# A change to a kernel

A Trainium2 kernel in Tile for eight cores. Each change is traced through the code before it is run; then its result is given, and at the end why.

## The inputs

From the reference program:

~~~python
kernel_name = 'mk_seq_preln_d2_jaxref_r8_9781be'
~~~

The reference program's inputs, by name, type and shape, before any split over the cores:

~~~text
L0_attn_x: bfloat16 [8, 256, 128]
L0_attn_Wqa: bfloat16 [128, 64]
L0_attn_Wqb: bfloat16 [64, 128]
L0_attn_Wkva: bfloat16 [128, 32]
L0_attn_Wkvb: bfloat16 [32, 64]
L0_attn_Wout: bfloat16 [128, 128]
L0_attn_bout: bfloat16 [128]
L0_ffn_W1: bfloat16 [8, 128, 512]
L0_ffn_b1: bfloat16 [8, 512]
L0_ffn_W2: bfloat16 [8, 512, 128]
L0_ffn_b2: bfloat16 [8, 128]
L0_ffn_gate_W: bfloat16 [128, 8]
L0_ffn_shared_W: bfloat16 [128, 128]
L0_ffn_shared_b: bfloat16 [128]
L0_ffn_gamma: bfloat16 [128]
L0_ffn_beta: bfloat16 [128]
L1_attn_norm_w: bfloat16 [128]
L1_attn_Wq: bfloat16 [128, 128]
L1_attn_Wk: bfloat16 [128, 128]
L1_attn_Wv: bfloat16 [128, 128]
L1_attn_Wo: bfloat16 [128, 128]
L1_attn_Wu: bfloat16 [128, 128]
L1_ffn_gate_w: bfloat16 [128, 8]
L1_ffn_gate_b: bfloat16 [8]
L1_ffn_w1: bfloat16 [8, 128, 512]
L1_ffn_b1: bfloat16 [8, 512]
L1_ffn_w2: bfloat16 [8, 512, 128]
L1_ffn_b2: bfloat16 [8, 128]
~~~

## The kernel

This version passes the check below. Parts that the changes do not touch are left out, as marked.

~~~python
import numpy as np
import ml_dtypes
from contextlib import ExitStack
import concourse.bass as bass
import concourse.tile as tile
from concourse import mybir
F32 = mybir.dt.float32
BF = mybir.dt.bfloat16
ALU = mybir.AluOpType
AF = mybir.ActivationFunctionType
AX = mybir.AxisListType
P = 128
def input_shard_spec():
    return {"L0_attn_x": (("core_a", "core_b", "hbm"), None, None)}
def _const_bf():
    i = np.arange(P)
    maskq = np.where(i[None, :] > i[:, None], -30000.0, 0.0)
    same = (i[:, None] // 32) == (i[None, :] // 32)
# ... lines 19 to 23 left out
    perm = np.zeros((P, 2, 2, P))
# ... lines 25 to 50 left out
def kernel(tc, ins, outs):
    nc = tc.nc
    V, S, G, T, SY = nc.vector, nc.scalar, nc.gpsimd, nc.tensor, nc.sync
# ... lines 54 to 57 left out
    cb_d = nc.inline_tensor(cb_np, name="cbf")
# ... lines 59 to 62 left out
    with tc.tile_pool(name="sb", bufs=1) as sb, tc.tile_pool(name="wk", bufs=2) as wk, es:
        made = {}
        def st(shape, dt, name):
            if name not in made:
                made[name] = sb.tile(shape, dt, name=name)
            return made[name]
# ... lines 69 to 73 left out
        def phase(**tags):
            close_phase()
            ph_["n"] += 1
            ph_["stack"] = ExitStack()
            ph_["ps"] = ph_["stack"].enter_context(
                tc.tile_pool(name=f"ps{ph_['n']}", bufs=1, space=bass.MemoryType.PSUM, reuse_waits="tile"))
            ph_["tags"] = tags
        def bank(name, tag="b", dt=F32):
            return ph_["ps"].tile([P, 512 if dt == F32 else 1024], dt, name=name, tag=tag, bufs=ph_["tags"][tag])
        es.enter_context(tc.manual_schedule(engines={ET.Activation, ET.PE, ET.DVE}))
        es.callback(close_phase)
        phase(b=8)
# ... lines 86 to 99 left out
        f0_gate = st([P, 8], BF, "f0_gate")
# ... lines 101 to 106 left out
        rows = st([1, 128 + 8], BF, "rows")
        SY.dma_start(out=rows[:, 0:128], in_=ins["L0_ffn_shared_b"][:].unsqueeze(0))
        SY.dma_start(out=rows[:, 128:136], in_=ins["L1_ffn_gate_b"][:].unsqueeze(0))
        W1, W2, B2 = [], [], []
# ... lines 111 to 115 left out
        lw = st([P, 5, P], BF, "lw")
        nw = st([P, 1], BF, "nw")
        gb = st([P, 2, P], BF, "gb")
        def load_ffn(l, n1, n2, nb2):
            SY.dma_start(out=B2[l][:], in_=ins[nb2][:, :])
            for h in range(2):
                e = slice(4 * h, 4 * h + 4)
                SY.dma_start(out=W1[l][:, e, :], in_=ins[n1][e].rearrange("e d f -> d e f"))
# ... lines 124 to 128 left out
        for i, k in enumerate(["Wq", "Wk", "Wv", "Wo", "Wu"]):
            SY.dma_start(out=lw[:, i, :], in_=ins["L1_attn_" + k][:, :])
        SY.dma_start(out=nw[:], in_=ins["L1_attn_norm_w"][:].unsqueeze(1))
        f1_gate = st([P, 8], BF, "f1_gate")
        SY.dma_start(out=f1_gate[:], in_=ins["L1_ffn_gate_w"][:, :])
# ... lines 134 to 140 left out
        G.memset(onesb[:], 1.0)
        ones = onesb[0:1, :]
        identt = st([P, P], BF, "identt")
        G.affine_select(out=identt[:], in_=onesb[:], pattern=[[-1, P]], compare_op=ALU.is_equal, fill=0.0,
                        base=0, channel_multiplier=1)
        ident = identt[:]
        keep = st([P, P], BF, "keep")
# ... lines 148 to 153 left out
        S.preload_act_table_set("natural_log_exp_and_others")
        def stats_a(x, i, name):
            mv = st([P, 2, 2], F32, name + "mv")
            b6 = wk.tile([P, 6], F32, name=f"{name}b6{i}", tag="b6", bufs=4)
            V.bn_stats(out=b6[:], in_=x[:, i, :])
            V.bn_aggr(out=mv[:, i, :], in_=b6[:])
            return mv
        def rsqrt(mv, i, name, scale=1.0, bias=None):
            rs = st([P, 2], F32, name + "rs")
            ln_ = wk.tile([P, 1], F32, name=f"{name}ln{i}", tag="ln_", bufs=4)
            S.activation(out=ln_[:], in_=mv[:, i, 1:2], func=AF.Ln, scale=scale, bias=eps5 if bias is None else bias)
            S.activation(out=rs[:, i:i + 1], in_=ln_[:], func=AF.Exp, scale=-0.5)
            return rs
        def warm(n, tag="b"):
            ph_["w"] = ph_.get("w", 0) + 1
            d = bank(f"warm{ph_['w']}", tag)
            for _ in range(n):
                T.matmul(d[:], lhsT=ident, rhs=W1[0][:, 0, :], start=True, stop=True, skip_group_check=True)
        def transposes(name, srcs, tag="b"):
            pt = bank(name, tag, BF)
            for k, s_ in enumerate(srcs):
                T.transpose(out=pt[:, k * P:(k + 1) * P], in_=s_, identity=ident)
            return pt
        qb = st([P, 2, 16, 32], BF, "qb")
        kb = st([P, 2, 4, 32], BF, "kb")
        wc = st([96, 352], BF, "wc")
        vau = st([P, 2, 4, 9], BF, "vau")
        V.memset(wc[:], 0.0)
        V.memset(qb[:], 0.0)
        G.memset(kb[:], 0.0)
        G.memset(kb[:, :, :, 24:25], 1.0)
# ... lines 185 to 190 stand in the diff
        S.copy(out=xT[:], in_=pxt[:, 0:256])
        pw = bank("pw")
        T.matmul(pw[:, 0:96], lhsT=ident, rhs=wa[:], start=True, stop=False)
        T.matmul(pw[:, 0:96], lhsT=negj[:], rhs=wa[:], start=False, stop=True)
        wah = st([P, 96], BF, "wah")
# ... lines 196 to 201 left out
        G.tensor_copy(out=qd, in_=q4)
        G.tensor_copy(out=wc[64:96, 128:160].rearrange("p (g d) -> p g d", g=4), in_=k4[:, :, :, 0])
        G.tensor_copy(out=wc[64:96, 320:352].rearrange("p (g d) -> p g d", g=4), in_=k4[:, :, :, 1])
        V.tensor_copy(out=wah[:], in_=pw[:, 0:96])
        V.tensor_copy(out=qsd[:, :, :, 0::2], in_=q4[:, :, :, 1::2])
        V.tensor_tensor(out=wal[:], in0=pw[:, 0:96], in1=wah[:], op=ALU.subtract)
        V.tensor_copy(out=qsd[:, :, :, 1::2], in_=q4[:, :, :, 0::2])
        V.tensor_copy(out=ksd[:, :, 0::2], in_=k4[:, :, 1::2, 0])
        V.tensor_copy(out=ksd[:, :, 1::2], in_=k4[:, :, 0::2, 0])
        pqa = bank("pqa")
# ... lines 212 to 217 left out
        V.tensor_copy(out=qah[:], in_=pqa[0:96, 0:256])
        V.tensor_tensor(out=qal[:], in0=pqa[0:96, 0:256], in1=qah[:], op=ALU.subtract)
# ... lines 220 to 223 left out
        for i in range(2):
            V.tensor_scalar(out=cst[:, i, :], in0=cf[:, 16 * i:16 * i + 16], scalar1=rs0[:, i:i + 1], scalar2=None, op0=ALU.mult)
        for i in range(2):
            pq = bank(f"pq{i}")
            pqs.append(pq)
            T.matmul(pq[:, 0:352], lhsT=qah[:, i * P:(i + 1) * P], rhs=wc[:], start=True, stop=False)
            T.matmul(pq[:, 0:352], lhsT=qal[:, i * P:(i + 1) * P], rhs=wc[:], start=False, stop=True)
        def rope_mul(i):
            V.tensor_tensor(
                out=rot[:, i].rearrange("p c (h d) -> p c h d", d=8),
                in0=pqs[i][:, 0:320].rearrange("p (c h d) -> p c h d", c=2, d=8),
                in1=cst[:, i, :].rearrange("p (c d) -> p c d", c=2).unsqueeze(2).to_broadcast([P, 2, 20, 8]),
                op=ALU.mult)
        def rope_add(i):
            V.tensor_tensor(out=rr[:, i], in0=rot[:, i, 0, :], in1=rot[:, i, 1, :], op=ALU.add)
            rq = rr[:, i, 0:128].rearrange("p (h d) -> p h d", d=8)
            rk = rr[:, i, 128:160].rearrange("p (h d) -> p h d", d=8)
            S.copy(out=kb[:, i, :, 0:16].rearrange("p h (c d) -> p h c d", c=2),
                   in_=rk.unsqueeze(2).to_broadcast([P, 4, 2, 8]))
            S.copy(out=qb[:, i, :, 0:24].rearrange("p h (c d) -> p h c d", c=3)[:, :, 0::2, :],
                   in_=rq.unsqueeze(2).to_broadcast([P, 16, 2, 8]))
            S.activation(out=vau[:, i, :, 0:8], in_=pqs[i][:, 320:352].rearrange("p (g d) -> p g d", g=4),
                         func=AF.Copy, scale=rs0[:, i:i + 1])
            return rq, rk
        def low_terms(i, rq, rk):
            V.tensor_tensor(out=kb[:, i, :, 16:24], in0=rk, in1=kb[:, i, :, 0:8], op=ALU.subtract)
            V.tensor_tensor(out=qb[:, i, :, 8:16], in0=rq, in1=qb[:, i, :, 0:8], op=ALU.subtract)
# ... lines 251 to 258 left out
        def q_transpose(name, with_k):
            pts = [bank(f"{name}{jj}", "b", BF) for jj in range(2)]
            pkt = bank(name + "k", "b", BF) if with_k else None
            for i in range(2):
                if with_k:
                    T.transpose(out=pkt[:, i * P:(i + 1) * P], in_=kb[:, i].rearrange("p g c -> p (g c)"), identity=ident)
                for j in range(4):
                    T.transpose(out=pts[j // 2][:, (j % 2) * 256 + i * P:(j % 2) * 256 + (i + 1) * P],
                                in_=qb[:, i, 4 * j:4 * j + 4, :].rearrange("p g c -> p (g c)"), identity=ident)
            if with_k:
                V.tensor_copy(out=kT[:], in_=pkt[:, 0:256])
            for jj in range(2):
                (S.copy if jj else V.tensor_copy)(
                    out=qT[:, 2 * jj:2 * jj + 2], in_=pts[jj][:, 0:512].rearrange("p (j t) -> p j t", j=2))
        q_transpose("qTp", True)
        xp = st([P, 2, P], F32, "xp")
        for i in range(2):
            G.tensor_tensor(out=xp[:, i, :], in0=x0[:, i, :], in1=boutb[:], op=ALU.add)
        x1 = st([P, 2, P], F32, "x1")
        flag = st([1, 1], mybir.dt.int32, "flag")
        def attn0(check):
            phase(po=2, s=6)
            pos = [bank(f"po{i}", "po") for i in range(2)]
            o_ps = [po[:, 0:144].rearrange("p (h d) -> p h d", d=9) for po in pos]
            units = [(p, g) for p in range(3) for g in range(4)]
            pTs, masks = {}, {}
            def scores(u):
                p, g = u
                s2 = bank(f"s{p}{g}", "s")
                r = slice(32 * g, 32 * g + 32)
# ... lines 289 to 293 left out
                pT = pTs[u] = wk.tile([P, 512], BF, name=f"pT{p}{g}", tag="pT", bufs=12)
                S.activation(out=pT[:], in_=s2[:], func=AF.Exp, scale=float(8 ** -0.5))
                if p < 2:
                    v_ = pT[:].rearrange("p (j i t) -> p j i t", j=2, i=2)[:, :, 0, :]
                else:
                    v_ = pT[:].rearrange("p (j t) -> p j t", j=4)
# ... lines 300 to 306 stand in the diff
                first = u == (0, 0)
                for jj in range(2 if p < 2 else 4):
                    h = 4 * g + jj + (2 * p if p < 2 else 0)
                    if p < 2:
                        b = 2 * jj * P
                        T.matmul(o_ps[0][:, h, :], lhsT=pT[:, b:b + P], rhs=vau[:, 0, g, :],
                                 start=first and jj == 0, stop=True, skip_group_check=True)
                        T.matmul(o_ps[1][:, h, :], lhsT=pT[:, b + P:b + 256], rhs=vau[:, 0, g, :],
                                 start=first and jj == 0, stop=False, skip_group_check=True)
                    else:
# ... lines 317 to 334 stand in the diff
                px[i] = bank(f"px{i}", "s")
                T.matmul(px[i][:, 0:P], lhsT=oT[:, i, :], rhs=wout[:], start=True, stop=True)
            def residual(i):
                V.tensor_tensor(out=x1[:, i, :], in0=px[i][:, 0:P], in1=xp[:, i, :], op=ALU.add)
            U = units
            for k in range(6):
                scores(U[k])
            for k in range(0, 12, 2):
                mask(U[k])
                if k == 8:
                    finish(0)
                mask(U[k + 1])
# ... lines 347 to 349 left out
                    scores(U[k + 6])
                    scores(U[k + 7])
                if k == 8:
                    project(0)
            residual(0)
# ... lines 355 to 362 stand in the diff
            ok = st([P, 2, 32], F32, "ok")
            rs_ = rsum[:].rearrange("p i h -> p (i h)")
            V.tensor_scalar(out=ok[:, 0], in0=rs_, scalar1=1e-30, scalar2=None, op0=ALU.is_gt)
# ... lines 366 to 374 stand in the diff
            maskb = c_("maskq").unsqueeze(1).to_broadcast([P, 4, P])
            for kind, (qi, ki) in enumerate([(0, 0), (1, 1), (1, 0)]):
                for g in range(4):
                    sc = bank(f"sc{kind}{g}")
                    r = slice(32 * g, 32 * g + 24)
                    o = sc[:].rearrange("p (j k) -> p j k", j=4)
                    if kind < 2:
                        T.matmul(o, lhsT=ident, rhs=maskb, start=True, stop=False, skip_group_check=True)
                    for j in range(4):
                        T.matmul(o[:, j, :], lhsT=qT[r, j, qi * P:(qi + 1) * P], rhs=kT[r, ki * P:(ki + 1) * P],
                                 start=(kind == 2), stop=True, skip_group_check=True)
                    V.tensor_reduce(out=mx[:, kind, g, :], in_=o, axis=AX.X, op=ALU.max)
            qb4 = qb[:].rearrange("p i (j g) c -> p i g j c", g=4)
            V.tensor_scalar(out=qb4[:, 0, :, :, 24], in0=mx[:, 0], scalar1=-1.0, scalar2=None, op0=ALU.mult)
            V.tensor_tensor(out=mx[:, 1], in0=mx[:, 1], in1=mx[:, 2], op=ALU.max)
# ... lines 390 to 396 stand in the diff
            hT = st([P, 256], BF, f"hT{l}")
            hlT = st([P, 256], BF, f"hlT{l}")
            rs = st([P, 2], F32, f"f{l}rs")
            def evict(dst, pt, i):
                if l == 0:
                    V.tensor_copy(out=dst[:, i * P:(i + 1) * P], in_=pt[:, 0:P])
                else:
                    V.tensor_copy(out=dst[:].rearrange("p (q m) -> p q m", q=2)[:, :, 64 * i:64 * i + 64],
                                  in_=pt[:, 0:P].rearrange("p (m q) -> p q m", q=2))
            def norm(i):
                m_, r_ = mv[:, i, 0:1], rs[:, i:i + 1]
                V.tensor_scalar(out=hh[:, i, :], in0=x[:, i, :], scalar1=m_, scalar2=r_, op0=ALU.subtract, op1=ALU.mult)
                G.tensor_scalar(out=hf[:, i, :], in0=x[:, i, :], scalar1=m_, scalar2=r_, op0=ALU.subtract, op1=ALU.mult)
                G.tensor_tensor(out=hl[:, i, :], in0=hf[:, i, :], in1=hh[:, i, :], op=ALU.subtract)
# ... lines 411 to 417 stand in the diff
                S.preload_act_table_set("gelu_and_others")
            evict(hT, transposes(f"ph{l}0", [hh[:, 0, :]], "y"), 0)
            norm(1)
# ... lines 421 to 460 stand in the diff
                py = bank(f"py{l}{e}{i}", "y")
                for c in range(4):
                    T.matmul(py[:, 0:P], lhsT=hs[c // 2][:, c % 2, i * P:(i + 1) * P], rhs=W2[l][:, e, c, :],
# ... lines 464 to 486 stand in the diff
                    pb1 = bank("pb1", "h", BF)
                    for l in range(2):
# ... lines 489 to 534 stand in the diff
            for i in range(2):
                rs = rsqrt(mv, i, "o")
            def scaled(i):
                V.scalar_tensor_tensor(out=x2[:, i], in0=acc[:, i], scalar=mv[:, i, 0:1], in1=gb[:, 0, :],
                                       op0=ALU.subtract, op1=ALU.mult)
            def added(i):
                V.scalar_tensor_tensor(out=x2[:, i], in0=x2[:, i], scalar=rs[:, i:i + 1], in1=x1b[:, i],
                                       op0=ALU.mult, op1=ALU.add)
            return x2, scaled, added
# ... lines 544 to 556 stand in the diff
            mv = stats_a(x2, 0, "c")
            added(1)
            stats_a(x2, 1, "c")
            for i in range(2):
                rx = rsqrt(mv, i, "cx", 1.0 + 1e-6, eps11)
            for i in range(2):
                rz = rsqrt(mv, i, "c")
            pts = []
# ... lines 565 to 576 stand in the diff
            va2 = st([P, 2, 16, 9], BF, "va2")
# ... lines 578 to 584 stand in the diff
                exs.append(ex)
# ... lines 586 to 614 stand in the diff
                    if n < 4:
                        m = 32 * (n + 1)
                        T.matmul(o, lhsT=pqk[0:m, 0, 128:256], rhs=vflat[0][0:m], start=True, stop=True)
                    else:
# ... lines 619 to 666 stand in the diff
                                   scalar=float(128 ** -0.5), in1=cf[:, 32:50].rearrange("p (i n) -> p i n", i=2)[:, :, 0:8],
                                   op0=ALU.mult, op1=ALU.add)
            lm = st([P, 2], F32, "lm")
# ... lines 670 to 684 stand in the diff
                G.tensor_tensor(out=xg[:, i], in0=z[:, i], in1=x2[:, i], op=ALU.add)
            gT = st([8, 256], BF, "gT")
            ao = st([P, 2, P], BF, "ao")
            aoT = st([P, 2, P], BF, "aoT")
# ... lines 689 to 722 stand in the diff
                             rhs=gT[:, i * P:(i + 1) * P], start=True, stop=True)
                S.copy(out=pgs[:, a:b, :].rearrange("p n t -> p (n t)"), in_=pG[:, 0:(b - a) * P])
                return i, a, b
# ... lines 726 to 776 stand in the diff
        rv = nc.values_load(flag[0:1, 0:1], min_val=0, max_val=P)
        with tc.If(rv < P):
            row_max()
            ffn1(*attn1(*ffn0(*attn0(False), False)))
            close_phase()
        every = st([P, 8, 256], BF, "every")
        with tc.collective(replica_groups=[list(range(8))], shared_outs=[every[:]], sems=1) as cc:
            (recv,) = cc.sems
            inc = cc.remote_dma_broadcast_einops(every[:], mine[:].rearrange("p i d -> p (i d)"), remote_sem=recv,
                                                 repeat="R p f -> S p R f")
            cc.wait_inc(recv, inc, acquire=[every[:]])
        SY.dma_start(out=out.rearrange("b (p q) d -> p b (q d)", q=2), in_=every[:])
~~~

## The check

Each version is built for the chip and then run in the instruction-level simulator with its race detector on. The run must end, and the outputs must be finite and agree with the reference within bounds. A version can fail by a data race, a semaphore race, a deadlock, NaN or inf, wrong values, a read of memory that it has not written, or a refusal by the build. The simulator fills memory that was never written with NaN and refuses most reads of bytes that still belong to an earlier tile. Tile gives a tile its slot at its first write; tiles of one tag take their slots in the order in which the code first writes them, while other ready work may be reordered; a deadlock over slots is found when the kernel is built.

## Change 1, to the kernel above

~~~diff
--- before.py
+++ after.py
@@ -185,6 +185,9 @@
         G.memset(vau[:], 1.0)
         G.affine_select(out=keep[:], in_=onesb[:], pattern=[[1, P]], compare_op=ALU.is_ge, fill=0.0,
                         base=0, channel_multiplier=-1)
+        keep64 = st([P, 64], BF, "keep64")
+        for h in range(2):
+            G.tensor_copy(out=keep64[64 * h:64 * h + 64, :], in_=keep[64 * h:64 * h + 64, 64 * h:64 * h + 64])
         pxt = transposes("pxt", [x0[:, 0, :], x0[:, 1, :]])
         xT = st([P, 256], BF, "xT")
         mv0 = [stats_a(x0, i, "a") for i in range(2)][0]
@@ -300,7 +303,11 @@
                 masks[u] = (v_, 2 if p < 2 else 4)
             def mask(u):
                 v_, n = masks[u]
-                V.tensor_tensor(out=v_, in0=v_, in1=keep[:].unsqueeze(1).to_broadcast([P, n, P]), op=ALU.mult)
+                kp = keep[:].unsqueeze(1).to_broadcast([P, n, P])
+                if check:
+                    V.tensor_tensor(out=v_, in0=v_, in1=kp, op=ALU.mult)
+                else:
+                    V.scalar_tensor_tensor(out=v_, in0=v_, scalar=1e30, in1=kp, op0=ALU.min, op1=ALU.mult)
             def values(u):
                 p, g = u
                 pT = pTs[u]
@@ -317,18 +324,14 @@
                         T.matmul(o_ps[1][:, h, :], lhsT=pT[:, jj * P:(jj + 1) * P], rhs=vau[:, 1, g, :],
                                  start=False, stop=True, skip_group_check=True)
             rsum = st([P, 2, 16], F32, "rsum")
-            rec = st([P, 2, 16], F32, "rec")
             ob = st([P, 2, P], BF, "ob")
             oT = st([P, 2, P], BF, "oT")
             px = [None, None]
             mv = [None]
             def finish(i):
-                V.reciprocal(out=rec[:, i, :], in_=o_ps[i][:, :, 8])
+                V.reciprocal(out=rsum[:, i, :], in_=o_ps[i][:, :, 8])
                 V.tensor_tensor(out=ob[:, i, :].rearrange("p (h d) -> p h d", d=8), in0=o_ps[i][:, :, 0:8],
-                                in1=rec[:, i, :].unsqueeze(2).to_broadcast([P, 16, 8]), op=ALU.mult)
-            def save_sum(i):
-                if check:
-                    V.tensor_copy(out=rsum[:, i, :], in_=o_ps[i][:, :, 8])
+                                in1=rsum[:, i, :].unsqueeze(2).to_broadcast([P, 16, 8]), op=ALU.mult)
             def project(i):
                 pt = transposes(f"pot{i}", [ob[:, i, :]], "s")
                 (V.tensor_copy if i else S.copy)(out=oT[:, i, :], in_=pt[:, 0:P])
@@ -355,8 +358,6 @@
             mv = stats_a(x1, 0, "f0")
             finish(1)
             project(1)
-            save_sum(0)
-            save_sum(1)
             return mv, residual
         def sums_ok():
             rsum = made["rsum"]
@@ -366,9 +367,11 @@
             V.scalar_tensor_tensor(out=ok[:, 1], in0=rs_, scalar=1e30, in1=ok[:, 0], op0=ALU.is_lt, op1=ALU.mult)
             okb = st([P, 1], BF, "okb")
             V.tensor_reduce(out=okb[:], in_=ok[:, 1], axis=AX.X, op=ALU.min)
-            pf = bank("pfl", "y")
+            return okb
+        def count_ok(okb):
+            pf = bank("pfl", "m")
             T.matmul(pf[0:1, 0:1], lhsT=okb[:], rhs=onesb[:, 0:1], start=True, stop=True)
-            V.tensor_copy(out=flag[:], in_=pf[0:1, 0:1])
+            return pf
         def row_max():
             phase(b=8)
             mx = st([P, 3, 4, 4], F32, "mx")
@@ -390,7 +393,7 @@
             V.tensor_scalar(out=qb4[:, 1, :, :, 24], in0=mx[:, 1], scalar1=-1.0, scalar2=None, op0=ALU.mult)
             q_transpose("qTm", False)
         b1T = st([P, 2, 32], F32, "b1T")
-        def ffn_front(l, x, gate_w, mv, residual, fill):
+        def ffn_front(l, x, gate_w, mv, residual, fill, after_gate):
             hh = st([P, 2, P], BF, f"hh{l}")
             hl = st([P, 2, P], BF, f"hl{l}")
             hf = st([P, 2, P], F32, f"hf{l}")
@@ -411,7 +414,7 @@
             rsqrt(mv, 0, f"f{l}")
             norm(0)
             residual(1)
-            phase(y=2, h=6)
+            phase(y=2, h=5, m=1)
             stats_a(x, 1, f"f{l}")
             rsqrt(mv, 1, f"f{l}")
             if l == 0:
@@ -421,40 +424,47 @@
             fill()
             evict(hT, transposes(f"ph{l}1", [hh[:, 1, :]], "y"), 1)
             early = [ffn_w1(l, hT, 0)]
-            early.append(ffn_w1(l, hT, 1))
             for i in range(2):
                 evict(hlT, transposes(f"pl{l}{i}", [hl[:, i, :]], "y"), i)
-            pg = bank(f"pg{l}", "y")
-            lg = pg[:, 0:16].rearrange("p (i e) -> p i e", i=2)
-            for i in range(2):
-                c = slice(i * P, (i + 1) * P)
-                T.matmul(lg[:, i], lhsT=hT[:, c], rhs=gate_w[:], start=True, stop=False)
-                if l == 1:
-                    T.matmul(lg[:, i], lhsT=ones, rhs=rows[:, 128:136], start=False, stop=False)
-                T.matmul(lg[:, i], lhsT=hlT[:, c], rhs=gate_w[:], start=False, stop=True)
             top = st([P, 2, 8], F32, f"top{l}")
             lgs = st([P, 2, 8], F32, f"lgs{l}")
-            V.tensor_copy(out=lgs[:], in_=lg)
-            for i in range(2):
-                V.max(out=top[:, i, :], in_=lgs[:, i])
+            def gate():
+                pg = bank(f"pg{l}", "m")
+                lg = pg[:, 0:16].rearrange("p (i e) -> p i e", i=2)
+                for i in range(2):
+                    c = slice(i * P, (i + 1) * P)
+                    T.matmul(lg[:, i], lhsT=hT[:, c], rhs=gate_w[:], start=True, stop=False)
+                    if l == 1:
+                        T.matmul(lg[:, i], lhsT=ones, rhs=rows[:, 128:136], start=False, stop=False)
+                    T.matmul(lg[:, i], lhsT=hlT[:, c], rhs=gate_w[:], start=False, stop=True)
+                V.tensor_copy(out=lgs[:], in_=lg)
+                for i in range(2):
+                    V.max(out=top[:, i, :], in_=lgs[:, i])
+                after_gate(lgs, top)
+            early.append(ffn_w1(l, hT, 1, gate))
             return hT, lgs, top, early
-        def ffn_w1(l, hT, e):
-            hs = []
-            for a in range(2):
-                hE = wk.tile([P, 2, 256], BF, name=f"hE{l}{e}{a}", tag="hE", bufs=8)
-                pH = bank(f"pH{l}{e}{a}", "h")
+        def ffn_w1(l, hT, e, mid=None):
+            hs = [wk.tile([P, 2, 256], BF, name=f"hE{l}{e}{a}", tag="hE", bufs=8) for a in range(2)]
+            pHs = [None, None]
+            def mm(a):
+                pHs[a] = bank(f"pH{l}{e}{a}", "h")
                 for k in range(2):
                     c = 2 * a + k
-                    T.matmul(pH[:, k * 256:(k + 1) * 256], lhsT=W1[l][:, e, c * P:(c + 1) * P], rhs=hT[:], start=True, stop=True)
+                    T.matmul(pHs[a][:, k * 256:(k + 1) * 256], lhsT=W1[l][:, e, c * P:(c + 1) * P], rhs=hT[:], start=True, stop=True)
+            def act(a):
                 for k in range(2):
                     b = b1T[:, l, 4 * e + 2 * a + k:4 * e + 2 * a + k + 1]
-                    if l == 0 or a == 0 or e % 2 == 0:
-                        S.activation(out=hE[:, k, :], in_=pH[:, k * 256:(k + 1) * 256],
-                                     func=AF.Gelu if l == 0 else AF.Relu, bias=b)
+                    o = pHs[a][:, k * 256:(k + 1) * 256]
+                    if l == 0 or a == 0 or e < 3:
+                        S.activation(out=hs[a][:, k, :], in_=o, func=AF.Gelu if l == 0 else AF.Relu, bias=b)
                     else:
-                        V.tensor_scalar(out=hE[:, k, :], in0=pH[:, k * 256:(k + 1) * 256], scalar1=b, scalar2=0.0,
-                                        op0=ALU.add, op1=ALU.max)
-                hs.append(hE)
+                        V.tensor_scalar(out=hs[a][:, k, :], in0=o, scalar1=b, scalar2=0.0, op0=ALU.add, op1=ALU.max)
+            mm(0)
+            mm(1)
+            act(0)
+            if mid is not None:
+                mid()
+            act(1)
             return hs
         def ffn_w2(l, e, hs, comb, acc, dst):
             for i in range(2):
@@ -464,23 +474,32 @@
                              start=(c == 0), stop=(c == 3))
                 V.scalar_tensor_tensor(out=dst[:, i, :], in0=py[:, 0:P], scalar=comb[:, i, e:e + 1],
                                        in1=acc[:, i, :], op0=ALU.mult, op1=ALU.add)
-        def ffn_experts(l, hT, early, comb, acc, dst, hooks):
+        def ffn_experts(l, hT, early, comb, first, acc, dst, hooks):
             hs = list(early)
             for e in range(8):
-                ffn_w2(l, e, hs[e], comb, acc, dst if e == 7 else acc)
+                ffn_w2(l, e, hs[e], comb, first if e == 0 else acc, dst if e == 7 else acc)
                 if len(hs) < 8:
                     hs.append(ffn_w1(l, hT, len(hs)))
-                if e in hooks:
-                    hooks[e]()
-        def comb_T(l, comb):
+                for h in hooks.get(e, ()):
+                    h()
+        def b2_hooks(l, comb, acc):
             cbf = st([P, 2, 8], BF, f"cbf{l}")
-            V.tensor_copy(out=cbf[:], in_=comb[:])
-            pt = bank(f"pct{l}", "y", BF)
-            for i in range(2):
-                T.transpose(out=pt[0:8, i * P:(i + 1) * P], in_=cbf[:, i, :], identity=ident)
             cT = st([8, 256], BF, f"cT{l}")
-            V.tensor_copy(out=cT[:], in_=pt[0:8, 0:256])
-            return cT
+            t = {}
+            def a():
+                V.tensor_copy(out=cbf[:], in_=comb[:])
+            def b():
+                t["p"] = bank(f"pct{l}", "m", BF)
+                for i in range(2):
+                    T.transpose(out=t["p"][0:8, i * P:(i + 1) * P], in_=cbf[:, i, :], identity=ident)
+            def c():
+                V.tensor_copy(out=cT[:], in_=t["p"][0:8, 0:256])
+                t["b"] = bank(f"pb{l}", "m")
+                for i in range(2):
+                    T.matmul(t["b"][:, i * P:(i + 1) * P], lhsT=cT[:, i * P:(i + 1) * P], rhs=B2[l][:], start=True, stop=True)
+            def d():
+                V.tensor_tensor(out=acc[:], in0=acc[:], in1=t["b"][:, 0:256].rearrange("p (i d) -> p i d", i=2), op=ALU.add)
+            return {0: [a], 1: [b], 2: [c], 3: [d]}
         def ffn0(mv, residual, first):
             def fill():
                 if first:
@@ -489,46 +508,55 @@
                         T.transpose(out=pb1[:, l * 32:(l + 1) * 32], in_=b1s[:, l, :], identity=ident[0:32, 0:32])
                     S.copy(out=b1T[:].rearrange("p l c -> p (l c)"), in_=pb1[:, 0:64])
                 warm(3, "h")
-            hT, lg, top, early = ffn_front(0, x1, f0_gate, mv, residual, fill)
             dl = st([P, 2], F32, "dl")
             th = st([P, 2], F32, "th")
             w2m = st([P, 2], F32, "w2m")
             comb = st([P, 2, 8], F32, "comb0")
             m1 = st([P, 2, 8], F32, "m1")
             m2 = st([P, 2, 8], F32, "m2")
-            V.tensor_tensor(out=dl[:], in0=top[:, :, 0], in1=top[:, :, 1], op=ALU.subtract)
-            S.activation(out=th[:], in_=dl[:], func=AF.Tanh, scale=0.5)
-            psh = bank("psh", "y")
+            def after_gate(lg, top):
+                V.tensor_tensor(out=dl[:], in0=top[:, :, 0], in1=top[:, :, 1], op=ALU.subtract)
+                S.activation(out=th[:], in_=dl[:], func=AF.Tanh, scale=0.5)
+                for i in range(2):
+                    V.tensor_scalar(out=m2[:, i], in0=lg[:, i], scalar1=top[:, i, 1:2], scalar2=None, op0=ALU.is_ge)
+                V.tensor_scalar(out=w2m[:], in0=th[:], scalar1=-0.5, scalar2=0.5, op0=ALU.mult, op1=ALU.add)
+                for i in range(2):
+                    V.tensor_scalar(out=m1[:, i], in0=lg[:, i], scalar1=top[:, i, 0:1], scalar2=th[:, i:i + 1],
+                                    op0=ALU.is_ge, op1=ALU.mult)
+                for i in range(2):
+                    V.scalar_tensor_tensor(out=comb[:, i], in0=m1[:, i], scalar=w2m[:, i:i + 1], in1=m2[:, i],
+                                           op0=ALU.add, op1=ALU.mult)
+            hT, lg, top, early = ffn_front(0, x1, f0_gate, mv, residual, fill, after_gate)
+            psh = bank("psh", "m")
             for i in range(2):
                 T.matmul(psh[:, i * P:(i + 1) * P], lhsT=hT[:, i * P:(i + 1) * P], rhs=f0_sw[:], start=True, stop=False)
                 T.matmul(psh[:, i * P:(i + 1) * P], lhsT=ones, rhs=rows[:, 0:128], start=False, stop=True)
             sh = st([P, 2, P], F32, "sh")
+            shh = st([P, 2, P], F32, "shh")
             S.activation(out=sh[:].rearrange("p i d -> p (i d)"), in_=psh[:, 0:256], func=AF.Gelu)
+            V.tensor_scalar(out=shh[:], in0=sh[:], scalar1=0.5, scalar2=None, op0=ALU.mult)
             early.append(ffn_w1(0, hT, 2))
-            for i in range(2):
-                V.tensor_scalar(out=m2[:, i], in0=lg[:, i], scalar1=top[:, i, 1:2], scalar2=None, op0=ALU.is_ge)
-            V.tensor_scalar(out=w2m[:], in0=th[:], scalar1=-0.5, scalar2=0.5, op0=ALU.mult, op1=ALU.add)
-            for i in range(2):
-                V.tensor_scalar(out=m1[:, i], in0=lg[:, i], scalar1=top[:, i, 0:1], scalar2=th[:, i:i + 1],
-                                op0=ALU.is_ge, op1=ALU.mult)
-            for i in range(2):
-                V.scalar_tensor_tensor(out=comb[:, i], in0=m1[:, i], scalar=w2m[:, i:i + 1], in1=m2[:, i],
-                                       op0=ALU.add, op1=ALU.mult)
-            cT = comb_T(0, comb)
-            pb = bank("pb0", "y")
-            for i in range(2):
-                T.matmul(pb[:, i * P:(i + 1) * P], lhsT=cT[:, i * P:(i + 1) * P], rhs=B2[0][:], start=True, stop=True)
             acc = st([P, 2, P], F32, "acc0")
-            V.scalar_tensor_tensor(out=acc[:], in0=sh[:], scalar=0.5, in1=pb[:, 0:256].rearrange("p (i d) -> p i d", i=2),
-                                   op0=ALU.mult, op1=ALU.add)
             x1b = st([P, 2, P], F32, "x1b")
             for i in range(2):
                 G.tensor_tensor(out=x1b[:, i], in0=x1[:, i], in1=gb[:, 1, :], op=ALU.add)
-            def lw_transposes():
-                plw = transposes("plw", [lw[:, k, :] for k in range(5)], "y")
-                V.tensor_copy(out=lwT[:].rearrange("p k d -> p (k d)"), in_=plw[:, 0:640])
-                V.tensor_copy(out=nwf[:], in_=nw[:])
-            ffn_experts(0, hT, early, comb, acc, acc, {2: sums_ok, 3: lw_transposes} if first else {})
+            hooks = b2_hooks(0, comb, acc)
+            if first:
+                t = {}
+                def sums():
+                    t["ok"] = sums_ok()
+                def count():
+                    t["pf"] = count_ok(t["ok"])
+                def store():
+                    V.tensor_copy(out=flag[:], in_=t["pf"][0:1, 0:1])
+                def lw_t():
+                    t["lw"] = transposes("plw", [lw[:, k, :] for k in range(5)], "m")
+                def lw_out():
+                    V.tensor_copy(out=lwT[:].rearrange("p k d -> p (k d)"), in_=t["lw"][:, 0:640])
+                    V.tensor_copy(out=nwf[:], in_=nw[:])
+                for k, f in [(0, sums), (3, count), (4, store), (4, lw_t), (5, lw_out)]:
+                    hooks.setdefault(k, []).append(f)
+            ffn_experts(0, hT, early, comb, shh, acc, acc, hooks)
             S.preload_act_table_set("natural_log_exp_and_others")
             x2 = st([P, 2, P], F32, "x2")
             mv = [stats_a(acc, i, "o") for i in range(2)][0]
@@ -544,13 +572,12 @@
         lwT = st([P, 5, P], BF, "lwT")
         nwf = st([P, 1], F32, "nwf")
         def attn1(x2, scaled, added):
-            phase(b=8)
+            phase(a=4, b=3, l=1)
             z = st([P, 2, P], F32, "z")
             zb = st([P, 2, P], BF, "zb")
             xn = st([P, 2, P], BF, "xn")
             zT = st([P, 2, P], BF, "zT")
             xnT = st([P, 2, P], BF, "xnT")
-            mr = st([P, 2], F32, "mr")
             scaled(0)
             added(0)
             scaled(1)
@@ -565,12 +592,12 @@
             for i in range(2):
                 V.tensor_scalar(out=xn[:, i], in0=x2[:, i], scalar1=mv[:, i, 0:1], scalar2=rx[:, i:i + 1],
                                 op0=ALU.subtract, op1=ALU.mult)
-                pts.append(transposes(f"pxn{i}", [xn[:, i]]))
-            V.scalar_tensor_tensor(out=mr[:], in0=mv[:, :, 0], scalar=-1.0, in1=rz[:], op0=ALU.mult, op1=ALU.mult)
+                pts.append(transposes(f"pxn{i}", [xn[:, i]], "a"))
             for i in range(2):
                 V.tensor_scalar(out=xnT[:, i], in0=pts[i][:, 0:P], scalar1=nwf[:, 0:1], scalar2=None, op0=ALU.mult)
             for i in range(2):
-                S.activation(out=zb[:, i], in_=x2[:, i], func=AF.Identity, scale=rz[:, i:i + 1], bias=mr[:, i:i + 1])
+                V.tensor_scalar(out=zb[:, i], in0=x2[:, i], scalar1=mv[:, i, 0:1], scalar2=rz[:, i:i + 1],
+                                op0=ALU.subtract, op1=ALU.mult)
                 G.tensor_scalar(out=z[:, i], in0=x2[:, i], scalar1=mv[:, i, 0:1], scalar2=rz[:, i:i + 1],
                                 op0=ALU.subtract, op1=ALU.mult)
             pqk = st([P, 2, 256], BF, "pqk")
@@ -578,7 +605,7 @@
             G.memset(va2[:], 1.0)
             pps, exs = [], []
             for i in range(2):
-                pp = bank(f"pp{i}")
+                pp = bank(f"pp{i}", "a")
                 pps.append(pp)
                 T.matmul(pp[:, 0:384], lhsT=xnT[:, i], rhs=lwT[:, 0:3].rearrange("p k d -> p (k d)"), start=True, stop=True)
                 ex = wk.tile([P, 256], F32, name=f"ex{i}", tag="ex")
@@ -586,29 +613,33 @@
                 S.activation(out=ex[:], in_=pp[:, 0:256], func=AF.Exp)
             for i in range(2):
                 S.copy(out=va2[:, i, :, 0:8], in_=pps[i][:, 256:384].rearrange("p (h d) -> p h d", d=8))
-            pzt = transposes("pzt", [zb[:, 0], zb[:, 1]])
-            pm = bank("pm")
+            pzt = transposes("pzt", [zb[:, 0], zb[:, 1]], "b")
+            pm = bank("pm", "l")
             for i in range(2):
                 T.matmul(pm[:, 4 * i:4 * i + 4], lhsT=zb[:, i], rhs=c_("seg"), start=True, stop=True)
                 T.matmul(pm[:, 128 + i * P:128 + (i + 1) * P], lhsT=c_("cum"), rhs=zb[:, i], start=True, stop=True)
+            S.copy(out=zT[:].rearrange("p i t -> p (i t)"), in_=pzt[:, 0:256])
+            mst = st([P, 8], BF, "mst")
             for i in range(2):
                 V.tensor_scalar(out=exs[i][:], in0=exs[i][:], scalar1=1.0, scalar2=None, op0=ALU.min)
                 V.scalar_tensor_tensor(out=pqk[:, i], in0=pps[i][:, 0:256], scalar=0.0, in1=exs[i][:], op0=ALU.max, op1=ALU.add)
-            mst = st([P, 8], BF, "mst")
-            V.tensor_copy(out=mst[:], in_=pm[:, 0:8])
+                if i == 0:
+                    V.tensor_copy(out=mst[:], in_=pm[:, 0:8])
             qTf = st([P, 2, P], BF, "qTf")
             kTf = st([P, 2, P], BF, "kTf")
             qm = st([P, 2, 4, P], BF, "qm")
             hmv = c_("hm").rearrange("p (j t) -> p j t", j=4)
             vflat = [va2[:, i].rearrange("p h d -> p (h d)") for i in range(2)]
+            sbr = st([P, 7, 144], BF, "sbr")
             sbk = st([P, 7, 144], BF, "sbk")
             def qk_transposes(i):
-                pt = transposes(f"pqt{i}", [pqk[:, i, 0:P], pqk[:, i, P:256]])
-                V.tensor_tensor(out=qm[:, i], in0=pt[:, 0:P].unsqueeze(1).to_broadcast([P, 4, P]), in1=hmv, op=ALU.mult)
-                S.copy(out=kTf[:, i], in_=pt[:, P:256])
-                S.copy(out=qTf[:, i], in_=pt[:, 0:P])
+                ptq = transposes(f"ptq{i}", [pqk[:, i, 0:P]], "b")
+                ptk = transposes(f"ptk{i}", [pqk[:, i, P:256]], "b")
+                V.tensor_tensor(out=qm[:, i], in0=ptq[:, 0:P].unsqueeze(1).to_broadcast([P, 4, P]), in1=hmv, op=ALU.mult)
+                S.copy(out=kTf[:, i], in_=ptk[:, 0:P])
+                S.copy(out=qTf[:, i], in_=ptq[:, 0:P])
             def states(q):
-                pst = bank(f"pst{q}")
+                pst = bank(f"pst{q}", "b")
                 nn = 3 if q < 2 else 1
                 for n in range(3 * q, 3 * q + nn):
                     o = pst[:, (n % 3) * 144:(n % 3) * 144 + 144]
@@ -619,48 +650,52 @@
                         m = 32 * (n - 3)
                         T.matmul(o, lhsT=pqk[:, 0, 128:256], rhs=vflat[0], start=True, stop=False)
                         T.matmul(o, lhsT=pqk[0:m, 1, 128:256], rhs=vflat[1][0:m], start=False, stop=True)
-                return pst
-            def states_out(q, pst):
+                S.copy(out=sbr[:, 3 * q:3 * q + nn, :].rearrange("p n c -> p (n c)"), in_=pst[:, 0:nn * 144])
+            def states_out(q):
                 nn = 3 if q < 2 else 1
-                V.tensor_tensor(out=sbk[:, 3 * q:3 * q + nn, :],
-                                in0=pst[:, 0:nn * 144].rearrange("p (n c) -> p n c", n=nn),
+                V.tensor_tensor(out=sbk[:, 3 * q:3 * q + nn, :], in0=sbr[:, 3 * q:3 * q + nn, :],
                                 in1=c_("blk").unsqueeze(1).to_broadcast([P, nn, 144]), op=ALU.mult)
+            aT = [[wk.tile([P, 2, 4, 64], BF, name=f"aT{i}{b}", tag="aT", bufs=4) for b in range(2)] for i in range(2)]
+            pas = {}
+            def lin_scores(i):
+                for b in range(2):
+                    pas[i, b] = bank(f"pa{i}{b}", "a")
+                for h in range(2):
+                    t = slice(64 * h, 64 * h + 64)
+                    for g in (0, 2, 1, 3):
+                        r = slice(32 * g, 32 * g + 32)
+                        T.matmul(pas[i, g // 2][t, (g % 2) * 256:(g % 2) * 256 + 256].rearrange("p (j t) -> p j t", j=4),
+                                 lhsT=kTf[r, i, t], rhs=qm[r, i, :, t], start=True, stop=True,
+                                 skip_group_check=True)
+            def lin_mask(i, b, direct):
+                k64 = keep64[:].unsqueeze(1).to_broadcast([P, 8, 64])
+                dst = aT[i][b][:].rearrange("p g j t -> p (g j) t")
+                src = pas[i, b][:].rearrange("p (x t) -> p x t", t=64)
+                if not direct:
+                    S.copy(out=dst, in_=src)
+                    src = dst
+                V.tensor_tensor(out=dst, in0=src, in1=k64, op=ALU.mult)
             qk_transposes(0)
-            ps0 = states(0)
-            S.copy(out=zT[:].rearrange("p i t -> p (i t)"), in_=pzt[:, 0:256])
+            states(0)
             qk_transposes(1)
-            aT = [[wk.tile([P, 4, P], BF, name=f"aT{i}{g}", tag="aT", bufs=8) for g in range(4)] for i in range(2)]
-            keepb = keep[:].unsqueeze(1).to_broadcast([P, 4, P])
-            def lin_scores(i):
-                for g in range(4):
-                    pa = bank(f"pa{i}{g}")
-                    r = slice(32 * g, 32 * g + 32)
-                    T.matmul(pa[:], lhsT=kTf[r, i, :], rhs=qm[r, i].rearrange("p j t -> p (j t)"), start=True, stop=True)
-                    dst = aT[i][g]
-                    pv = pa[:].rearrange("p (j t) -> p j t", j=4)
-                    if g % 2:
-                        S.copy(out=dst[:], in_=pv)
-                        G.affine_select(out=dst[:], in_=dst[:], pattern=[[0, 4], [1, P]], compare_op=ALU.is_ge,
-                                        fill=0.0, base=0, channel_multiplier=-1)
-                    else:
-                        V.tensor_tensor(out=dst[:], in0=pv, in1=keepb, op=ALU.mult)
             lin_scores(0)
-            pu = bank("pu")
+            pu = bank("pu", "b")
             for i in range(2):
                 T.matmul(pu[:, i * P:(i + 1) * P], lhsT=zT[:, i], rhs=lwT[:, 4], start=True, stop=True)
             T.matmul(pu[:, 256:264], lhsT=lw[:, 4, :], rhs=mst[:], start=True, stop=True)
+            lin_scores(1)
             wst = st([P, 8], BF, "wst")
+            ub = st([P, 2, P], F32, "ub")
             V.tensor_copy(out=wst[:], in_=pu[:, 256:264])
-            ub = st([P, 2, P], F32, "ub")
             S.copy(out=ub[:].rearrange("p i d -> p (i d)"), in_=pu[:, 0:256])
-            states_out(0, ps0)
-            ps1 = states(1)
+            states(1)
+            lin_mask(0, 0, True)
             L = st([P, 2, 9], F32, "L")
             scr = st([P, 2, P], F32, "scr")
-            pl = bank("plg")
+            pl = bank("plg", "b")
             for i in range(2):
                 T.matmul(pl[:, 8 * i:8 * i + 8], lhsT=zT[:, i], rhs=wst[:], start=True, stop=True)
-                V.tensor_tensor_reduce(out=scr[:, i], in0=pm[:, 128 + i * P:128 + (i + 1) * P], in1=ub[:, i],
+                V.tensor_tensor_reduce(out=scr[:, i], in0=ub[:, i], in1=pm[:, 128 + i * P:128 + (i + 1) * P],
                                        scale=cf[:, 50 + i:51 + i], scalar=0.0, op0=ALU.mult, op1=ALU.add,
                                        accum_out=L[:, i, 8:9])
             V.scalar_tensor_tensor(out=L[:, :, 0:8], in0=pl[:, 0:16].rearrange("p (i n) -> p i n", i=2),
@@ -670,15 +705,16 @@
             V.tensor_reduce(out=lm[:], in_=L[:], axis=AX.X, op=ALU.max)
             V.tensor_tensor(out=L[:], in0=L[:], in1=lm[:].unsqueeze(2).to_broadcast([P, 2, 9]), op=ALU.subtract)
             S.activation(out=L[:], in_=L[:], func=AF.Exp)
-            states_out(1, ps1)
-            ps2 = states(2)
-            lin_scores(1)
+            lin_mask(0, 1, False)
+            states(2)
+            states_out(0)
             V.tensor_reduce(out=lm[:], in_=L[:], axis=AX.X, op=ALU.add)
-            V.reciprocal(out=lm[:], in_=lm[:])
+            rec = st([P, 2], F32, "rec")
+            V.reciprocal(out=rec[:], in_=lm[:])
             gbf = st([P, 2, 8], BF, "gbf")
-            V.tensor_tensor(out=gbf[:], in0=L[:, :, 0:8], in1=lm[:].unsqueeze(2).to_broadcast([P, 2, 8]), op=ALU.mult)
+            V.tensor_tensor(out=gbf[:], in0=L[:, :, 0:8], in1=rec[:].unsqueeze(2).to_broadcast([P, 2, 8]), op=ALU.mult)
             gcur = st([P, 2], F32, "gcur")
-            V.tensor_tensor(out=gcur[:], in0=L[:, :, 8], in1=lm[:], op=ALU.mult)
+            V.tensor_tensor(out=gcur[:], in0=L[:, :, 8], in1=rec[:], op=ALU.mult)
             xg = st([P, 2, P], F32, "xg")
             for i in range(2):
                 G.tensor_scalar(out=z[:, i], in0=z[:, i], scalar1=gcur[:, i:i + 1], scalar2=None, op0=ALU.mult)
@@ -689,34 +725,40 @@
             den = st([P, 2, 16], F32, "den")
             pn = [None, None]
             def lin_values(i):
-                pn[i] = bank(f"pn{i}")
+                pn[i] = bank(f"pn{i}", "b")
                 num = pn[i][:, 0:144]
-                if i == 1:
-                    T.matmul(num, lhsT=qTf[:, 1, :], rhs=sbk[:, 3, :], start=True, stop=False, skip_group_check=True)
-                for g in (0, 2, 1, 3):
-                    for j in range(4):
-                        h = 4 * g + j
-                        T.matmul(num[:, 9 * h:9 * h + 9], lhsT=aT[i][g][:, j, :], rhs=va2[:, i, h, :], start=(i == 0),
-                                 stop=True, skip_group_check=True)
+                for h in range(2):
+                    t = slice(64 * h, 64 * h + 64)
+                    inter = 2 * (2 * i + h) - 1
+                    if inter > 0:
+                        T.matmul(num[t, :], lhsT=qTf[:, i, t], rhs=sbk[:, inter, :], start=True, stop=False,
+                                 skip_group_check=True)
+                    for g in range(4):
+                        for j in range(4):
+                            c = 4 * g + j
+                            T.matmul(num[t, 9 * c:9 * c + 9], lhsT=aT[i][g // 2][t, g % 2, j, :], rhs=va2[t, i, c, :],
+                                     start=(inter < 0), stop=True, skip_group_check=True)
             def lin_out(i):
                 nv = pn[i][:, 0:144].rearrange("p (h d) -> p h d", d=9)
                 V.tensor_scalar(out=den[:, i], in0=nv[:, :, 8], scalar1=1e-6, scalar2=None, op0=ALU.add)
                 V.reciprocal(out=den[:, i], in_=den[:, i])
-                V.tensor_scalar(out=den[:, i], in0=den[:, i], scalar1=gcur[:, i:i + 1], scalar2=None, op0=ALU.mult)
                 V.tensor_tensor(out=ao[:, i].rearrange("p (h d) -> p h d", d=8), in0=nv[:, :, 0:8],
                                 in1=den[:, i].unsqueeze(2).to_broadcast([P, 16, 8]), op=ALU.mult)
-                pt = transposes(f"pat{i}", [ao[:, i]])
+            def ao_out(i):
+                pt = transposes(f"pat{i}", [ao[:, i]], "b")
                 S.copy(out=aoT[:, i], in_=pt[:, 0:P])
             pgt = bank("pgt", "b", BF)
             for i in range(2):
                 T.transpose(out=pgt[0:8, i * P:(i + 1) * P], in_=gbf[:, i, :], identity=ident)
+            lin_mask(1, 0, True)
             V.tensor_copy(out=gT[:], in_=pgt[0:8, 0:256])
+            lin_mask(1, 1, False)
             lin_values(0)
             pgs = st([P, 10, P], BF, "pgs")
             pg_sb = st([P, 10, P], BF, "pg_sb")
             order = [(0, n) for n in range(3)] + [(1, n) for n in range(7)]
             def gate_rows(i, a, b):
-                pG = bank(f"pG{a}")
+                pG = bank(f"pG{a}", "a")
                 for k in range(a, b):
                     n = order[k][1]
                     T.matmul(pG[:, (k - a) * P:(k - a + 1) * P], lhsT=sel[:, n * P:(n + 1) * P],
@@ -726,51 +768,62 @@
             def gated(i, a, b):
                 V.tensor_tensor(out=pg_sb[:, a:b, :], in0=pgs[:, a:b, :],
                                 in1=qTf[:, i].unsqueeze(1).to_broadcast([P, b - a, P]), op=ALU.mult)
+            states_out(1)
             r0_ = gate_rows(0, 0, 3)
-            lin_out(0)
-            states_out(2, ps2)
-            gated(*r0_)
             r1_ = gate_rows(1, 3, 7)
             r2_ = gate_rows(1, 7, 10)
             lin_values(1)
+            states_out(2)
+            lin_out(0)
+            gated(*r0_)
             gated(*r1_)
+            lin_out(1)
             gated(*r2_)
+            ao_out(0)
             x3 = st([P, 2, P], F32, "x3")
-            pxo = [bank(f"pxo{i}") for i in range(2)]
+            t3 = st([P, 2, P], F32, "t3")
+            pxo = [bank(f"pxo{i}", "a") for i in range(2)]
             def project(i, a, b):
+                o = pxo[i][:, 0:P]
                 for k in range(a, b):
                     n = order[k][1]
-                    T.matmul(pxo[i][:, 0:P], lhsT=pg_sb[:, k, :],
-                             rhs=sbk[:, n, :].rearrange("p (h d) -> p h d", d=9)[:, :, 0:8], start=(k == a), stop=False)
-                T.matmul(pxo[i][:, 0:P], lhsT=aoT[:, i], rhs=lwT[:, 3], start=False, stop=True)
+                    T.matmul(o, lhsT=pg_sb[:, k, :],
+                             rhs=sbk[:, n, :].rearrange("p (h d) -> p h d", d=9)[:, :, 0:8], start=(k == a), stop=(k == b - 1))
+            def attend(i):
+                T.matmul(pxo[i][:, P:256], lhsT=aoT[:, i], rhs=lwT[:, 3], start=True, stop=True)
             def residual(i):
-                V.tensor_tensor(out=x3[:, i], in0=pxo[i][:, 0:P], in1=xg[:, i], op=ALU.add)
+                V.tensor_tensor(out=t3[:, i], in0=pxo[i][:, 0:P], in1=xg[:, i], op=ALU.add)
+                V.scalar_tensor_tensor(out=x3[:, i], in0=pxo[i][:, P:256], scalar=gcur[:, i:i + 1], in1=t3[:, i],
+                                       op0=ALU.mult, op1=ALU.add)
             project(0, 0, 3)
-            lin_out(1)
+            attend(0)
+            ao_out(1)
             residual(0)
             mv3 = stats_a(x3, 0, "f1")
             project(1, 3, 10)
+            attend(1)
             return x3, mv3, residual
         mine = st([P, 2, P], BF, "mine")
         def ffn1(x3, mv, residual):
             x3b = st([P, 2, P], BF, "x3b")
             acc = st([P, 2, P], F32, "acc1")
-            hT, lg, top, early = ffn_front(1, x3, f1_gate, mv, residual, lambda: warm(3, "h"))
-            G.tensor_copy(out=x3b[:], in_=x3[:])
+            x3p = st([P, 2, P], F32, "x3p")
             mask = st([P, 2, 8], F32, "mask1")
-            for i in range(2):
-                V.tensor_scalar(out=mask[:, i], in0=lg[:, i], scalar1=top[:, i, 1:2], scalar2=None, op0=ALU.is_ge)
+            def after_gate(lg, top):
+                for i in range(2):
+                    V.tensor_scalar(out=mask[:, i], in0=lg[:, i], scalar1=top[:, i, 1:2], scalar2=None, op0=ALU.is_ge)
+            def fill():
+                G.tensor_copy(out=x3b[:], in_=x3[:])
+                warm(3, "h")
+            hT, lg, top, early = ffn_front(1, x3, f1_gate, mv, residual, fill, after_gate)
             perm = c_("perm").rearrange("p (a q m) -> p a q m", a=2, q=2)
+            pb = bank("pperm", "m")
+            for q in range(2):
+                for a in range(2):
+                    T.matmul(pb[:, q * P:(q + 1) * P], lhsT=perm[:, a, q, :], rhs=x3b[:, a, :], start=(a == 0), stop=(a == 1))
+            V.tensor_copy(out=x3p[:], in_=pb[:, 0:256].rearrange("p (i d) -> p i d", i=2))
             early.append(ffn_w1(1, hT, 2))
-            cT = comb_T(1, mask)
-            pb = bank("pb1", "y")
-            for q in range(2):
-                o = pb[:, q * P:(q + 1) * P]
-                for a in range(2):
-                    T.matmul(o, lhsT=perm[:, a, q, :], rhs=x3b[:, a, :], start=(a == 0), stop=False)
-                T.matmul(o, lhsT=cT[:, q * P:(q + 1) * P], rhs=B2[1][:], start=False, stop=True)
-            V.tensor_copy(out=acc[:], in_=pb[:, 0:256].rearrange("p (i d) -> p i d", i=2))
-            ffn_experts(1, hT, early, mask, acc, mine, {})
+            ffn_experts(1, hT, early, mask, x3p, acc, mine, b2_hooks(1, mask, acc))
         mvr = attn0(True)
         ffn1(*attn1(*ffn0(*mvr, True)))
         close_phase()
~~~

### Trace

1. The diff in order.
 - `keep64` [128,64] BF: two Pool copies from `keep`.
 - `mask`: a min with 1e30 when `check` is false.
 - `finish`: reciprocals go into `rsum`; `rec` and `save_sum` go.
 - `sums_ok` splits off `count_ok`, whose bank has tag `m`.
 - FFN phase: `y=2, h=5, m=1`; gate moved into `ffn_w1`'s `mid`.
 - `b2_hooks` replaces `comb_T`; `first` argument; `shh`, `x3p`.
 - attn1 phase: `a=4, b=3, l=1`; `zb` on Vector; `ptq`/`ptk`; `sbr`.
 - `lin_scores`: 64-token blocks, two groups per bank; `aT` four slots; `lin_values` in halves.
 - `gcur` applied in `residual`; new `rec` [P,2], `t3`.

2. `keep64[64 * h:64 * h + 64, :]` reads `keep[64h.., 64h..]`. For h=1, partition 64+p and column 64+t give t>=p. Input and output share partitions, both are in SBUF, and `keep` is written by the preceding Pool instruction. The copy is legal, and Tile orders the read.

3. Does storing the reciprocal break the flag? A sum of inf gives 0, which fails `is_gt 1e-30`. A sum of 0 gives inf, which fails `is_lt 1e30`. A NaN fails both comparisons. The product is taken of comparison results, so the count is still meaningful. On the rerun `sums_ok` is not called. The name `rec` is now made only in attn1 as [P,2], so the `made` cache cannot return the old [P,2,16] shape.

4. Tag `m` has one slot. In ffn0 the order is `pg0` (read by the `lgs` copy), `psh` (read by the Gelu), `pct0` at hook 1 (read at hook 2), `pb0` at hook 2 (read by `d` at hook 3), `pfl` at hook 3 (after `d`, since `count` is appended behind it), then `store` at 4, `plw` at 4 and `lw_out` at 5. Each reader is issued before the next tile's writer, and each engine's order agrees, so no cycle forms. In ffn1 the order is `pg1`, `pperm`, `pct1`, `pb1`, with the same result.

5. Tag `h` has five slots: `pb1`, `warm`, `pH000`, `pH001`, then `pH010`, `pH011`. In `ffn_w1`, both `mm` come before `act(0)`, so two banks must be free; the older ones are released by instructions issued earlier. `hE` keeps eight slots and at most four experts are live. The first writes stay in order: hs[0], then hs[1].

6. Who writes `acc` first? At e=0 `ffn_w2` takes `first` (`shh` or `x3p`) as `in1` and writes `acc`. At e=1 to 3 it reads `acc`, and hook 3 adds `t["b"]`. At e=7 it writes `dst`. `shh` is half of `sh`, and `x3p` is copied from `pperm`, whose two column groups run one after the other. `comb` and `mask1` are written inside `after_gate`, within `ffn_front`, before use. The arithmetic matches the old sum.

7. Tag `a` in attn1, four slots: pxn0, pxn1, pp0, pp1; then pa00, pa01, pa10, pa11; then pG0, pG3, pG7, pxo0; then pxo1. pa10 needs pp0's readers (Exp, `va2` copy, `pqk`), all issued earlier. pG0 needs `lin_mask(0,0)`, pG3 the Scalar copy of `lin_mask(0,1)`, pG7 `lin_mask(1,0)`, pxo0 `lin_mask(1,1)`. All precede in the code.

8. Tag `b`, three slots: pzt, ptq0, ptk0, pst0, ptq1, ptk1, pu, pst1, plg, pst2, pgt, pn0, pn1, pat0, pat1. pst2 takes pu's slot after `wst` and `ub`; pn0 takes plg's after `L`; pat1 takes pn0's after `lin_out(0)`. No wait points forward. A slot deadlock is closed.

9. `lin_values`: i=0,h=0 gives inter=-1, so each 9-column write starts alone. h=1 gives 1, state n=1 = 64 tokens. i=1 gives 3 and 5 = 128 and 192 tokens. `sbk[1]` comes from `states_out(0)`, and 3 and 5 from `states_out(1)`, both before their reader. The starting matmul with h=1 clears only quadrants 2 and 3, so h=0 rows keep their sums.

10. `residual`: (linear numerator/den)·Wo·gcur equals the former form, as `gcur` is per token row. In `pxo`, the group on columns 0:128 closes before `attend` starts columns 128:256, so clearing its bits harms nothing. Each Vector instruction has one PSUM input.

11. Now the writes of `lin_scores`. For i=0, h=0, t=0:64:
 - g=0: rows 0-31, `pas[0,0][0:64, 0:256]`.
 - g=2: rows 64-95, `pas[0,1][0:64, 0:256]`.
 - g=1: rows 32-63, `pas[0,0][0:64, 256:512]`.
 - g=3: rows 96-127, `pas[0,1][0:64, 256:512]`.
 h=1 repeats this on partitions 64:128, and i=1 in pa10 and pa11.
 The question: can g=0 and g=1 write bank pa00, quadrants 0 and 1, at once? They are different row tiles (0 and 32), both with K=32. The Trainium skill's TensorE page states that matmuls in distinct row groups run concurrently, starting about 4 ns apart. One with N=256 streams about 107 ns warm. With g=2 between, g=1 starts some 8 ns after g=0, while g=0 is still writing.

12. Is anything ordering them? Both are on TensorE with no wait between; they touch disjoint columns and have no data dependence. The alternation 0,2,1,3 puts one matmul between same-bank neighbours, far less than the streaming time. The Trainium skill's PSUM page says two TensorE writes from different row tiles of one tiling mode into one bank × quadrant raise PSUM_COLLISION, and that software must order them. In-order completion does not separate overlapping streams.

13. Did the removed code avoid this? It took `pa = bank(f"pa{i}{g}")`, one bank per row group, and `scores` and `sc{kind}{g}` still do. The change drops that separation. `skip_group_check=True` concerns accumulation groups, not bank access. The suspicion follows through to an unordered same-bank access.

14. `lin_values` also changes row tile between h=0 (rows 0-63) and h=1 (rows 64-127) in one bank, but the outputs lie in quadrants 0-1 and 2-3. The skill's PSUM page reports the collision of two row tiles for one bank × quadrant, so this is the lesser case.

15. `lin_mask`: columns (g%2)·256 + j·64 + t match the view of 8×64. All 128 partitions are written by the two halves before the read, so no unwritten bytes are met.

16. Weighing: slots, values and first writes close. The remaining fault is the pair g=0/g=1 (and g=2/g=3) in one bank and quadrants from different row tiles, with nothing between them. It arises in the first `lin_scores(0)`. The forecast is a PSUM bank conflict reported as a race, with some doubt over whether the detector models row-tile concurrency.

Verdict before the run: it fails with a data race (chance of passing: 36 in 100).

### Result

The version failed with a data race.

~~~text
concourse.bass_interp.WorkerRaceCondition: Worker process crashed during simulation: 1 (exit code 1), 2 (exit code 1), 3 (exit code 1), 4 (exit code 1), 5 (exit code 1), 6 (exit code 1), 7 (exit code 1), 8 (exit code 1)
Worker 1 raised bass_rust.PsumBankConflict: PSUM bank conflict (core 0): PE WRITE(pa00_836) and the earlier PE WRITE(pa00_836) both use PSUM bank 0, partitions 0-31, and nothing orders them: the earlier instruction is PE instruction #450 and engine PE is only synchronized with PE instructions through #438. PSUM collision: two Tensor Engine matmuls from different row tiles (stationary operands at SBUF partitions 0 and 32, tiling mode 32x64) write the same PSUM bank quadrant (partitions 0-63 and 0-63) without ordering. The PE array runs different row tiles of one tiling mode concurrently; on trn [cut]
Prior Instruction I-838 :  PE Matmult out=[dt.float32@pa00_836_set:[[512, 64], [1, 256]]] in=[dt.bfloat16@qm_810_set:[[1024, 32], [128, 4], [1, 64]], dt.bfloat16@kTf_809_set:[[256, 32], [1, 64]]] start_tensor_calc=True stop_tensor_calc=True tile_size=(32, 64) tile_position=(0, 0) ldweights=False  layer=timed_kernel
Current Instruction I-840 :  PE Matmult out=[dt.float32@pa00_836_set+256:[[512, 64], [1, 256]]] in=[dt.bfloat16@qm_810_set+32768:[[1024, 32], [128, 4], [1, 64]], dt.bfloat16@kTf_809_set+8192:[[256, 32], [1, 64]]] start_tensor_calc=True stop_tensor_calc=True tile_size=(32, 64) tile_position=(32, 0) ldweights=False  layer=timed_kernel
Prior Instruction Traceback:
File "kernel.py", line 828, in kernel
ffn1(*attn1(*ffn0(*mvr, True)))
File "kernel.py", line 681, in attn1
lin_scores(0)
File "kernel.py", line 667, in lin_scores
T.matmul(pas[i, g // 2][t, (g % 2) * 256:(g % 2) * 256 + 256].rearrange("p (j t) -> p j t", j=4),
~~~

## Trying a fix

Step 11 found this fault. Instructions I-838 and I-840 are its g=0 and g=1 writes to pa00_836, from stationary partitions 0 and 32 in mode 32x64. A repair must give each row group its own bank; the two token blocks can share it by column halves.

~~~diff
--- before.py
+++ after.py
@@ -659,21 +659,23 @@
             pas = {}
             def lin_scores(i):
-                for b in range(2):
-                    pas[i, b] = bank(f"pa{i}{b}", "a")
+                if i == 0:
+                    for g in range(4):
+                        pas[g] = bank(f"pa{g}", "a")
                 for h in range(2):
                     t = slice(64 * h, 64 * h + 64)
                     for g in (0, 2, 1, 3):
                         r = slice(32 * g, 32 * g + 32)
-                        T.matmul(pas[i, g // 2][t, (g % 2) * 256:(g % 2) * 256 + 256].rearrange("p (j t) -> p j t", j=4),
+                        T.matmul(pas[g][t, i * 256:(i + 1) * 256].rearrange("p (j t) -> p j t", j=4),
                                  lhsT=kTf[r, i, t], rhs=qm[r, i, :, t], start=True, stop=True,
                                  skip_group_check=True)
             def lin_mask(i, b, direct):
-                k64 = keep64[:].unsqueeze(1).to_broadcast([P, 8, 64])
-                dst = aT[i][b][:].rearrange("p g j t -> p (g j) t")
-                src = pas[i, b][:].rearrange("p (x t) -> p x t", t=64)
-                if not direct:
-                    S.copy(out=dst, in_=src)
-                    src = dst
-                V.tensor_tensor(out=dst, in0=src, in1=k64, op=ALU.mult)
+                k64 = keep64[:].unsqueeze(1).to_broadcast([P, 4, 64])
+                for k in range(2):
+                    dst = aT[i][b][:, k]
+                    src = pas[2 * b + k][:, i * 256:(i + 1) * 256].rearrange("p (j t) -> p j t", j=4)
+                    if not direct:
+                        S.copy(out=dst, in_=src)
+                        src = dst
+                    V.tensor_tensor(out=dst, in0=src, in1=k64, op=ALU.mult)
             qk_transposes(0)
             states(0)
~~~

Each score bank now receives only row tile g, and the i=1 start clears bits but leaves the i=0 data. Tag a still has four slots: the four score tiles follow pxn0, pxn1, pp0 and pp1, whose readers precede, and pG0 follows all the masks. The remaining risk is a second fault in the 64-row lin_values or later code that the first run never reached. The slot order closes, so a pass is likely. Chance of passing: 77 in 100.

The patched version passed the check.

The pass confirms that one bank per row group answers the message; the patched version was not run on a chip. The patch cures the fault and adds no explicit wait. It gives up some overlap: `lin_mask` for block 0 now reads banks that `lin_scores(1)` also writes, so it waits for both blocks, and each mask takes twice as many instructions: two where `direct` is true and four where it is false. No run tested a hunk alone. The "must" before the patch is too strict: an ordering between the matmuls of different row groups, or outputs in different quadrants, would also meet the rule.

## Why change 1 failed

The rule goes by bank and quadrant, not by column: the Trainium skill's PSUM page records that two TensorE writes from different row tiles of one tiling mode into one bank and quadrant raise error 1004 at four or more fp32 columns, so a chip would be harmed; here each writes 256. Before the change `pa = bank(f"pa{i}{g}")` gave each row group a bank of its own.

The trace in hindsight. The forecast was right. Steps 11 and 12 decided it.

Step 14 is incomplete: it weighs the h=0 to h=1 change but not the carrier matmul issued in every half except i=0, h=0 (`if inter > 0`), whose `lhsT=qTf[:, i, t]` contracts over all 128 partitions before 64-row matmuls write the same rows. That is another tiling mode, and the patched version keeps those lines.

The result settles the doubt in step 16 over whether the detector models row tiles. The patched version keeps the printed slot counts, `rsum`, the hooks and `gcur`, and its pass agrees with steps 3 to 6 and 8 to 10, though it does not show that step 3's inf, zero and NaN cases were exercised; step 7's list of tag `a` holds with four score tiles in place of `pa00` to `pa11`. Step 13's appeal to `scores` rests partly on left-out lines; the `sc{kind}{g}` banks and the removed `pa{i}{g}` are printed.

To carry over. When a change packs several small-K matmuls into one PSUM bank, check that those of one tiling mode writing the same 32-partition quadrants take their operands from the same row group, or that something orders them; disjoint columns and an interleaved issue order do not separate them.
